# A change to a kernel

A Trainium2 kernel in raw Bass. Each change is traced through the code before it is run; then its result is given, and at the end why.

## The inputs

From the reference program:

~~~python
kernel_name = 'mk_vit_tower_cls_d1_tok_img1024_r4_c936fc'
~~~

The reference program's inputs, by name, type and shape:

~~~text
x: float32 [16, 3, 112, 112]
cls_tok: float32 [1, 1, 256]
L0_tok_W: float32 [256, 768]
L0_tok_b: float32 [256]
L0_attn_Wqkv: float32 [768, 256]
L0_attn_bqkv: float32 [768]
L0_attn_Wo: float32 [256, 256]
L0_attn_bo: float32 [256]
L0_ffn_w1: float32 [1024, 256]
L0_ffn_b1: float32 [1024]
L0_ffn_w2: float32 [256, 1024]
L0_ffn_b2: float32 [256]
~~~

## The kernel

This version passes the check below. Parts that the changes do not touch are left out, as marked.

~~~python
from contextlib import ExitStack
import concourse.bass as bass
from concourse import mybir
ALU = mybir.AluOpType
ACT = mybir.ActivationFunctionType
AX_X = mybir.AxisListType.X
F32 = mybir.dt.float32
F32R = mybir.dt.float32r
F16 = mybir.dt.float16
F8 = mybir.dt.float8e4
P = 128
IMAGES, TOKENS, D = 16, 50, 256
PATCHES = TOKENS - 1
TILE = 2 * TOKENS
TILES = IMAGES * TOKENS // TILE
PATCH_DIM = 768
KP = PATCH_DIM // P
KD = D // P
HEADS, HD = 16, 16
CHUNK = 3 * HD
QKV = HEADS * CHUNK
QUADS, QTOK = 4, 25
ROWS = QTOK * HEADS
# ... lines 24 to 27 left out
EXACT = 3
FF = 4 * D
KF = FF // P
EPS = 1e-5
SCALE = float(HD) ** -0.5
# ... lines 33 to 39 stand in the diff
    return (PB[b][1] - PB[b][0]) * P
def cols_of(b):
    return (PB[b][1] - PB[b][0]) * 2 * PATCHES
def piece(b, c):
    return slice(*CHUNKS[b][c])
def build(nc, xt0, xt1, xt2, wt, wqkvt, wot, w1t, w2t, columns, bqkv_rows, bo_rows, b2_rows, identity, v_rows, out):
    xt = [xt0, xt1, xt2]
    with ExitStack() as ctx:
        def sb(name, shape, dt=F32):
            return ctx.enter_context(nc.sbuf_tensor(name, shape, dt))
        def sem(name):
            return ctx.enter_context(nc.semaphore(name))
        def halves(name, shape):
            return sb(name + "_hi", shape, F32R), sb(name + "_lo", shape, F32R)
        x0_sb = sb("x0_sb", [P, KP, cols_of(0)])
        x1_sb = sb("x1_sb", [P, KP, cols_of(1)])
        x2_sb = sb("x2_sb", [P, KP, cols_of(2)])
        x_sb = [x0_sb, x1_sb, x2_sb]
        w_sb = sb("w_sb", [P, KP, D])
        wqkv_sb = sb("wqkv_sb", [P, KD, QKV])
# ... lines 60 to 65 stand in the diff
        cols = sb("cols", [P, 2 * KD + KF])
        tok_col, cls_col, b1_col = cols[:, 0:KD], cols[:, KD:2 * KD], cols[:, 2 * KD:]
        ident = sb("ident", [P, P])[:, :]
        bqkv_sb = sb("bqkv_sb", [P, QKV])
        bo_sb = sb("bo_sb", [P, D])
        b2_sb = sb("b2_sb", [P, D])
        b2_q = sb("b2_q", [P, D], F16)
        minus_half = sb("minus_half", [P, 1])
# ... lines 74 to 80 stand in the diff
        h1 = h0_bo
        stats = sb("stats", [P, 2, 2, 6])
        mv = sb("mv", [P, 2, 2, 2])
        var_eps = sb("var_eps", [P, 2, 2])
        rstd = sb("rstd", [P, 2, 2])
        shift_by = sb("shift_by", [P, 2, 2])
        xn2 = sb("xn2", [P, 2, D])
        qkv_sb = sb("qkv_sb", [P, 2, QKV])
# ... lines 89 to 91 left out
        shifted = sb("shifted", [P, 2, QH // 2, 2 * TOKENS])
        probs = sb("probs", [P, 2, QH // 2, P])
        probsT = sb("probsT", [P, 2, QH, TOKENS])
        att = sb("att", [P, 2, HEADS, 32])
        rsum = sb("rsum", [P, 2, HEADS])
# ... lines 97 to 104 stand in the diff
        psum = ctx.enter_context(nc.psum_tensor("psum", [P, 8, 512], F32))
        p_scores = psum[:, 0:2, :].rearrange("p b (g s) -> p b g s", s=SLOT)
        p_slots = psum[:, 0:2, :].rearrange("p b (g s) -> p (b g) s", s=SLOT)
        p_probsT = psum[:, 2:4, :]
        p_turn2 = psum[:, 3, 0:KD * P]
        p_att = psum[:, 4, :]
        p_wide = psum[:, 5:7, :]
# ... lines 112 to 128 stand in the diff
        ident_in = sem("ident_in")
        cols_in = sem("cols_in")
        bqkv_in = sem("bqkv_in")
        bo_in = sem("bo_in")
        b2_in = sem("b2_in")
        v_stored = sem("v_stored")
        v_in = [sem(f"v_in{s}") for s in range(2)]
# ... lines 136 to 142 stand in the diff
        pe_att_even = sem("pe_att_even")
        pe_att = sem("pe_att")
        pe_valsT = sem("pe_valsT")
        pe_proj = sem("pe_proj")
        pe_turn2 = sem("pe_turn2")
        pe_ff1 = sem("pe_ff1")
        pe_ff2 = sem("pe_ff2")
        dve_init = sem("dve_init")
# ... lines 151 to 159 stand in the diff
        qT_done = sem("qT_done")
        kT_done = sem("kT_done")
        max_done = sem("max_done")
        shifted_done = sem("shifted_done")
        att_turned = sem("att_turned")
        rsum_done = sem("rsum_done")
        valsT_done = sem("valsT_done")
        h1_done = sem("h1_done")
# ... lines 168 to 174 stand in the diff
        w2q_done = sem("w2q_done")
        hf_done = sem("hf_done")
        h0_done = sem("h0_done")
        probs_done = sem("probs_done")
        probsT_done = sem("probsT_done")
        xn2_done = sem("xn2_done")
        xn2T_hi_done = sem("xn2T_hi_done")
        hq_done = sem("hq_done")
        pool_init = sem("pool_init")
        zeros_done = sem("zeros_done")
        pads_done = sem("pads_done")
        w1_lo_done = sem("w1_lo_done")
        eps1_done = sem("eps1_done")
        rstd1_done = sem("rstd1_done")
        h0bo_done = sem("h0bo_done")
        vals_done = sem("vals_done")
        eps2_done = sem("eps2_done")
        rstd2_done = sem("rstd2_done")
# ... lines 193 to 201 stand in the diff
        def v_keys(s):
            rows = v_rows[s].rearrange("j n w -> (j n w)").rearrange("(u q e) -> q u e", q=2 * TOKENS, e=CHUNK)
            return rows[:, :, 2 * HD:]
        def by_quads(x, t):
            return x[:, :, t].rearrange("p k (j n) -> p k j n", j=QUADS)
        block = ctx.enter_context(nc.Block())
        @block.sync
        def _(sp):
            def load_w(c):
                kc = piece(0, c)
                sp.dma_start(w_sb[:, kc, :], wt[:, kc, :]).then_inc(w_in[c], 16)
# ... lines 213 to 222 stand in the diff
            sp.dma_start(bo_sb[:, :], bo_rows).then_inc(bo_in, 16)
            for c in range(len(CHUNKS[2])):
                load_x(2, c)
            sp.dma_start(wo_sb[:, :, :], wot).then_inc(wo_in, 16)
            sp.dma_start(b2_sb[:, :], b2_rows).then_inc(b2_in, 16)
            sp.dma_start(w1_sb[:, :, :], w1t).then_inc(w1_in, 16)
            sp.wait_ge(pool_init, 4)
            for t in range(TILES):
                s = t % 2
                sp.wait_ge(qkv_done, t + 1)
                if t >= 2:
                    sp.wait_ge(v_in[s], 16 * (t // 2))
                for j in range(QUADS):
                    sp.dma_start(v_rows[s, j], qkv_sb[32 * j:32 * j + QTOK, s]).then_inc(v_stored, 16)
                sp.wait_ge(v_stored, 16 * QUADS * (t + 1))
                if t >= 2:
                    sp.wait_ge(pe_att, t - 1)
                sp.dma_start(v_sb[LEAD:LEAD + 2 * TOKENS, s, :, 0:HD], v_keys(s)).then_inc(v_in[s], 16)
                if t == 1:
                    sp.dma_start(w2_sb[:, :, :], w2t).then_inc(w2_in, 16)
            for t in range(TILES):
                sp.wait_ge(out_done, t + 1)
                for j in range(QUADS):
                    first = t * TILE + j * QTOK
                    sp.dma_start(out[first:first + QTOK, :],
                                 out_sb[32 * j:32 * j + QTOK, t % 4]).then_inc(out_stored[t % 4], 16)
            for stored in out_stored:
                sp.wait_ge(stored, 16 * QUADS * (TILES // 4))
        @block.tensor
        def _(pe):
            def product(dst, lhsT, rhs, first, last):
                pe.matmul(dst, lhsT[0], rhs[0], start=first, stop=False)
                pe.matmul(dst, lhsT[0], rhs[1], start=False, stop=False)
                return pe.matmul(dst, lhsT[1], rhs[0], start=False, stop=last)
            def keep_busy(n, bank):
                for _ in range(n):
                    pe.matmul(psum[:, bank, 0:IDLE_N].rearrange("p (r n) -> p r n", n=P), idle_in[:, :],
                              idle_in[:, :].unsqueeze(1).to_broadcast([P, IDLE_N // P, P]), start=True, stop=True)
            def patch(b, m, ks):
                n = cols_of(b)
                dst = psum[:, patch_bank(b, m), 0:n]
                for k in ks:
                    c = [a for a, z in CHUNKS[b]].index(k) if k in [a for a, z in CHUNKS[b]] else None
                    if c is not None:
                        pe.wait_ge(x_in[b][c], 16)
# ... lines 268 to 296 stand in the diff
                    pe.wait_ge(probsT_done, 3)
                    pe.wait_ge(h0_done, t)
                else:
                    pe.wait_ge(probsT_done, 2 * (t - 3) + 1)
# ... lines 301 to 334 stand in the diff
                pe.wait_ge(kT_done, t + 1)
                if t == 0:
                    pe.wait_ge(dve_init, 1)
                else:
                    pe.wait_ge(shifted_done, 2 * t)
                for g in range(QH):
                    for j in range(QUADS):
                        a, b = j % 2, j // 2
                        last = pe.matmul(p_scores[64 * a:64 * a + TOKENS, b, g, 0:TOKENS],
                                         qT[32 * j:32 * j + HD, t % 2, TOKENS * g:TOKENS * (g + 1)],
                                         kT[32 * j:32 * j + HD, t % 2, LEAD + TOKENS * g:LEAD + TOKENS * (g + 1)],
                                         start=True, stop=True)
                last.then_inc(pe_scores, 1)
# ... lines 348 to 361 stand in the diff
                    last = pe.transpose(p_probsT[:, b, i * P:(i + 1) * P], probs[:, b, i, :], ident)
                last.then_inc(pe_probsT, 1)
            def attend(t, odd):
                if odd:
                    pe.wait_ge(pe_att_even, t + 1)
                else:
                    pe.wait_ge(v_in[t % 2], 16 * (t // 2 + 1))
                    pe.wait_ge(probsT_done, 2 * t + 2)
                    if t == 0:
                        pe.wait_ge(hf_done, KD + 1)
                        pe.wait_ge(pool_init, 4)
# ... lines 373 to 375 left out
                for i in range(QH // 2):
                    for j in range(QUADS):
                        g = 2 * i + odd
                        last = pe.matmul(p_att[32 * j:32 * j + 32, TOKENS * g:TOKENS * (g + 1)],
                                         v_sb[rows, t % 2, QH // 2 * j + i, :],
                                         probsT[rows, j // 2, 2 * i + j % 2, :], start=True, stop=True)
                last.then_inc(pe_att if odd else pe_att_even, 1)
# ... lines 383 to 394 stand in the diff
                last.then_inc(pe_valsT, 1)
            def project(t):
                if t == 0:
                    pe.wait_ge(wo_in, 16)
                pe.wait_ge(valsT_done, t + 1)
                for k in range(KD):
                    last = pe.matmul(p_proj, valsT[:, t % 2, k].rearrange("p j n -> p (j n)"), wo_sb[:, k, :],
                                     start=(k == 0), stop=(k == KD - 1))
                last.then_inc(pe_proj, 1)
# ... lines 404 to 413 stand in the diff
            def ff1(n, iteration):
# ... lines 415 to 436 stand in the diff
                return psum[:, t % 2, 0:D]
            def ff2(t, iteration):
                if t == 0:
                    pe.wait_ge(w2q_done, 1)
                pe.wait_ge(hq_done, KF * (batch_of(FB, t) + 1))
                pe.wait_ge(shifted_done, min(2 * TILES, 2 * iteration + 2))
                if t >= 2:
                    pe.wait_ge(ff16_done, t - 1)
                for k in range(KF):
                    last = pe.matmul(p_ff2(t), hq[:, k, t].rearrange("p j n -> p (j n)"), w2_q[:, k, :], start=(k == 0), stop=(k == KF - 1))
# ... lines 447 to 461 stand in the diff
            qkv(1, 1)
            scores(0)
            for a, z in CHUNKS[1][1:]:
                for m in range(KD):
                    patch(1, m, range(a, z))
# ... lines 467 to 491 stand in the diff
                    qkv(i + 1, 0)
                    if i >= 3:
# ... lines 494 to 506 stand in the diff
                if i + 1 == TILES:
                    ff2(0, i)
# ... lines 509 to 532 stand in the diff
            dve.memset(idle_in[:, :].bitcast(F32), 0.0).then_inc(idle_ready, 1)
            dve.memset(psum[:, 0:2, :].rearrange("p b n -> p (b n)"), 0.0).then_inc(dve_init, 1)
# ... lines 535 to 544 stand in the diff
                dve.bn_stats(stats[:, 0, t % 2], h0[:, t % 2]).then_inc(stats1_done, 1)
            def gather1(t):
                dve.wait_ge(stats1_done, t + 1)
                if t >= 2:
                    dve.wait_ge(rstd1_done, t - 1)
                dve.bn_aggr(mv[:, 0, t % 2], stats[:, 0, t % 2]).then_inc(mv1_done, 1)
            def scale_qkv(t):
# ... lines 552 to 558 left out
                dve.scalar_tensor_tensor(qkv_sb[:, t % 2].rearrange("p (n c) -> p n c", n=2),
                                         p_wide[:, :, 0:QKV // 2], rstd[:, 0, t % 2:t % 2 + 1],
                                         bqkv_sb[:, :].rearrange("p (n c) -> p n c", n=2),
                                         ALU.mult, ALU.add).then_inc(qkv_done, 1)
            def turn_q(t):
                dve.wait_ge(qkv_done, t + 1)
# ... lines 565 to 581 left out
            def shift(t, b):
# ... lines 583 to 588 left out
                dve.tensor_tensor(shifted[:, b].rearrange("p i (g s) -> p (i g) s", s=TOKENS),
                                  p_scores[:, b, :, 0:TOKENS], m, ALU.subtract).then_inc(shifted_done, 1)
# ... lines 591 to 598 left out
            def add_attention(t):
                dve.wait_ge(pe_proj, t + 1)
                dve.wait_ge(h0bo_done, t + 1)
                dve.tensor_tensor(h1[:, t], p_proj, h0_bo[:, t], ALU.add).then_inc(h1_done, 1)
            def measure2(t):
                dve.wait_ge(h1_done, t + 1)
                dve.bn_stats(stats[:, 1, t % 2], h1[:, t]).then_inc(stats2_done, 1)
            def gather2(t):
                dve.wait_ge(stats2_done, t + 1)
                if t >= 2:
# ... lines 609 to 617 stand in the diff
                    dve.wait_ge(b2q_done, 1)
                if t >= 2:
                    dve.wait_ge(out_done, t - 1)
                dve.tensor_tensor(ff16[:, t % 2], psum[:, t % 2, 0:D], b2_q[:, :],
                                  ALU.add).then_inc(ff16_done, 1)
# ... lines 623 to 629 stand in the diff
            gather1(1)
            scale_qkv(0)
            dve.wait_ge(pool_init, 3)
            turn_q(0)
            turn_k(0)
            scale_qkv(1)
            maxima(0)
            shift(0, 0)
            shift(0, 1)
            turn_q(1)
            turn_k(1)
            low_w1(0)
# ... lines 642 to 648 stand in the diff
            gather1(2)
            low_w1(1)
            scale_qkv(2)
            turn_q(2)
            turn_k(2)
            measure1(3)
            gather1(3)
# ... lines 656 to 662 stand in the diff
                    invert(i - 1)
                    if i + 2 < TILES:
                        measure1(i + 2)
                        gather1(i + 2)
                maxima(i)
# ... lines 668 to 674 left out
                    turn_q(i + 1)
                    turn_k(i + 1)
                if i == 2:
                    measure1(i + 2)
                    gather1(i + 2)
# ... lines 680 to 686 stand in the diff
            invert(TILES - 1)
            round_out(1)
# ... lines 689 to 696 stand in the diff
            def high(dst, src):
                return act.activation(dst, src, ACT.Copy)
            def embed(b, m):
                act.wait_ge(pe_patch, KD * b + m + 1)
                if b == 0 and m == 0:
                    act.wait_ge(cols_in, 16)
                if m == 0:
                    act.wait_ge(pads_done, b + 1)
                images = hf[b][:, m].rearrange("p (i s) -> p i s", s=2 * 32)
                patches = psum[:, patch_bank(b, m), 0:cols_of(b)].rearrange("p (i s) -> p i s", s=PATCHES)
# ... lines 707 to 716 stand in the diff
                    act.wait_ge(stats1_done, t - 1)
                    act.wait_ge(h0bo_done, t - 1)
                act.activation(h0[:, t % 2], p_h0(t), ACT.Copy).then_inc(h0_done, 1)
            def normalise2(t):
# ... lines 721 to 732 left out
            def copy_probs(t, b):
# ... lines 734 to 737 left out
                act.activation(probsT[:, b], p_probsT[:, b, :].rearrange("p (g s) -> p g s", s=SLOT)[:, :, 0:TOKENS],
                               ACT.Copy).then_inc(probsT_done, 1)
            def copy_vals(t):
                act.wait_ge(pe_valsT, t + 1)
                if t >= 2:
                    act.wait_ge(pe_proj, t - 1)
                turned = p_valsT.rearrange("p (k j n) -> p (k j) n", k=KD, n=32)[:, :, 0:QTOK]
                act.activation(valsT[:, t % 2].rearrange("p k j n -> p (k j) n")[:, :, 0:QTOK], turned,
                               ACT.Copy).then_inc(valsT_done, 1)
# ... lines 747 to 756 stand in the diff
                act.wait_ge(pe_ff1, n + 1)
                if n == 0:
                    act.wait_ge(pool_init, 5)
                act.activation(hq[:, m, a:b].rearrange("p t j n -> p (t j) n")[:, :, 0:QTOK],
# ... lines 761 to 773 stand in the diff
            embed(1, 1)
            copy_probs(0, 0)
            copy_probs(0, 1)
            act.wait_ge(w1_in, 16)
            high(w1_h[0][:, 0], w1_sb[:, 0]).then_inc(w1_hi_done, 1)
# ... lines 779 to 796 stand in the diff
                if i >= 3:
                    copy_vals(i - 1)
                exponentials(i, 0)
                exponentials(i, 1)
                copy_probs(i, 0)
# ... lines 802 to 822 stand in the diff
            for n in range(16, 24):
                relu(n)
        @block.gpsimd
        def _(pool):
            pool.memset(minus_half[:, :], -0.5)
            pool.memset(mean_by[:, :], 1.0 / D).then_inc(pool_init, 1)
            def fill_hf(b):
                pool.memset(hf[b], 0.0).then_inc(zeros_done, 1)
                if b == 0:
                    pool.wait_ge(cols_in, 16)
                pool.wait_ge(zeros_done, b + 1)
                for k in range(KD):
                    first = hf[b][:, k].rearrange("p (i s) -> p i s", s=2 * 32)[:, :, 0]
                    cls = pool.tensor_copy(first, cls_col[:, k:k + 1].to_broadcast([P, columns_of(b) // 64]))
                cls.then_inc(pads_done, 1)
            pool.memset(v_sb[:, :, :, :], 0.0).then_inc(pool_init, 1)
            pool.memset(kT[:, :, 0:LEAD], 0.0)
            pool.memset(probs[:, :, :, :], 0.0).then_inc(pool_init, 1)
# ... lines 841 to 843 left out
            fill_hf(2)
            pool.wait_ge(pool_init, 2)
            pool.memset(v_sb[:, :, :, HD:HD + 1], 1.0).then_inc(pool_init, 1)
            def low(dst, src, hi):
# ... lines 848 to 854 stand in the diff
                pool.tensor_scalar(var_eps[:, norm, s], mv[:, norm, t % 2, 1:2], EPS, 0.0,
                                   ALU.add, ALU.add).then_inc(eps_done, 1)
                pool.wait_ge(eps_done, t + 1)
                pool.tensor_tensor(rstd[:, norm, s], var_eps[:, norm, s], minus_half[:, :],
# ... lines 859 to 861 left out
                pool.wait_ge(rstd_done, t + 1)
                pool.tensor_scalar(shift_by[:, norm, s], mv[:, norm, t % 2, 0:1], rstd[:, norm, s], -1.0,
                                   ALU.mult, ALU.mult).then_inc(shift_done, 1)
            def norm1(t):
# ... lines 866 to 877 stand in the diff
                scale_of(1, t, mv2_done, eps2_done, rstd2_done, shift2_done)
            def add_bo(t):
                if t == 0:
                    pool.wait_ge(bo_in, 16)
                pool.wait_ge(h0_done, t + 1)
                pool.tensor_tensor(h0_bo[:, t], h0[:, t % 2], bo_sb[:, :], ALU.add).then_inc(h0bo_done, 1)
# ... lines 884 to 889 left out
            def finish(t):
# ... lines 891 to 893 left out
                pool.tensor_tensor(out_sb[:, t % 4], ff16[:, t % 2], h1[:, t], ALU.add).then_inc(out_done, 1)
# ... lines 895 to 898 left out
            for k in range(KD):
                low_wqkv(k)
            pool.memset(hq[:, :, :, :, :].rearrange("p m t j n -> p (m t j n)").bitcast(F32), 0.0).then_inc(pool_init, 1)
            for i in range(TILES):
# ... lines 903 to 916 stand in the diff
            finish(1)
            norm2(TILES - 1)
            for t in range(2, TILES):
                finish(t)
def kernel(x, cls_tok, L0_tok_W, L0_tok_b, L0_attn_Wqkv, L0_attn_bqkv, L0_attn_Wo, L0_attn_bo,
# ... lines 922 to 933 left out
    patches = (np.asarray(x).reshape(IMAGES, 3, side, 16, side, 16).transpose(1, 3, 5, 0, 2, 4)
               .reshape(KP, P, IMAGES * PATCHES).transpose(1, 0, 2))
    arrays = {f"xt{b}": np.ascontiguousarray(patches[:, :, 2 * PATCHES * s:2 * PATCHES * e])
              for b, (s, e) in enumerate(PB)}
    arrays.update({
        "wt": blocks(np.asarray(L0_tok_W).T),
        "wqkvt": blocks(np.asarray(L0_attn_Wqkv).T),
# ... lines 941 to 952 left out
    v_rows = nc.dram_tensor("v_rows", (2, QUADS, QTOK, QKV), F32, kind="Internal").ap()
    out = nc.dram_tensor("out_0", (IMAGES * TOKENS, D), F32, kind="ExternalOutput").ap()
    build(nc, *args, v_rows, out)
    r = run(nc, [{f"in_{n}": a for n, a in arrays.items()}], core_ids=[0])
    return r.results[0]["out_0"].reshape(IMAGES, TOKENS, D)
~~~

## The check

Each version is built for the chip and then run in the instruction-level simulator with its race detector on. The run must end, and the outputs must be finite and agree with the reference within bounds. A version can fail by a data race, a semaphore race, a deadlock, NaN or inf, wrong values, a read of memory that it has not written, or a refusal by the build. The simulator fills memory that was never written with NaN and refuses most reads of bytes that still belong to an earlier tile.

## Change 1, to the kernel above

~~~diff
--- before.py
+++ after.py
@@ -33,7 +33,8 @@
 CHUNKS = [[(0, 2), (2, 4), (4, 5), (5, 6)], [(0, 2), (2, 4), (4, 6)], [(0, 2), (2, 4), (4, 6)]]
 CHUNKS_BEFORE = [0, 4, 7]
 PB = [(0, 2), (2, 5), (5, 8)]
-FB = [(0, 3), (3, 6), (6, 8)]
+FB = [(0, 2), (2, 5), (5, 8)]
+EXACT_FF = 0
 def batch_of(batches, t):
     return [n for n, (a, b) in enumerate(batches) if a <= t < b][0]
 def columns_of(b):
@@ -60,6 +61,7 @@
         w1_sb = sb("w1_sb", [P, KD, FF])
         w2_sb = sb("w2_sb", [P, KF, D])
         wo_sb = sb("wo_sb", [P, KD, D])
+        wqkv_c = sb("wqkv_c", [P, KD, QKV])
         wqkv_h = halves("wqkv", [P, KD, QKV])
         w1_h = halves("w1", [P, KD, FF])
         w2_q = sb("w2_q", [P, KF, D], F8)
@@ -74,7 +76,6 @@
         idle_in = sb("idle_in", [P, P], F32R)
         mean_by = sb("mean_by", [P, P])
         hf = [sb(f"hf{b}", [P, KD, columns_of(b)])[:, :, :] for b in range(3)]
-        hfc = [sb(f"hfc{b}", [P, KD, columns_of(b)])[:, :, :] for b in range(3)]
         hf_h = [None, halves("hf1", [P, KD, columns_of(1)]), halves("hf2", [P, KD, columns_of(2)])]
         h0 = sb("h0", [P, 2, D])
         h0_bo = sb("h0_bo", [P, TILES, D])
@@ -97,8 +98,8 @@
         rmax = sb("rmax", [P, 2, QH])
         vals = sb("vals", [P, 2, HEADS, HD])
         valsT = sb("valsT", [P, 2, KD, QUADS, 32])
-        xn2T_h = halves("xn2T", [P, KD, FB[-1][0], TILE])
-        xn2T_last = sb("xn2T_last", [P, KD, TILES - FB[-1][0], TILE])
+        xn2T = sb("xn2T", [P, KD, FB[EXACT_FF][1], TILE])
+        xn2T_h = halves("xn2T", [P, KD, TILES - FB[EXACT_FF][1], TILE])
         hq = sb("hq", [P, KF, TILES, QUADS, 32], F8)
         out_sb = x1_sb[:, :, :].rearrange("p k n -> p (k n)")[:, 0:4 * D].rearrange("p (s d) -> p s d", s=4)
         ff16 = x2_sb[:, 0, 0:D].bitcast(F16).rearrange("p (s d) -> p s d", s=2)
@@ -112,17 +113,16 @@
         p_valsT = psum[:, 7, 0:KD * P]
         p_proj = psum[:, 7, 0:D]
         def patch_bank(b, m):
-            return ((5, 6), (4, 7), (5, 6))[b][m]
+            return ((5, 6), (4, 7), (7, 5))[b][m]
         def p_h0(t):
-            return psum[:, (7, 4, 3)[t] if t < 3 else 2, 0:D]
-        def p_mean(b):
-            return psum[:, 3 if b == 0 else 7, 0:columns_of(b)]
+            return psum[:, (2, 3, 3)[t] if t < 3 else 2, 0:D]
+        p_wmean = psum[:, 2:4, 0:QKV // 2]
         def quads(x, t, k):
             b = batch_of(PB, t)
             return x[b][:, k, P * (t - PB[b][0]):P * (t - PB[b][0] + 1)]
         x_in = [[sem(f"x{b}_in{c}") for c in range(len(CHUNKS[b]))] for b in range(3)]
         w_in = [sem(f"w_in{c}") for c in range(len(CHUNKS[0]))]
-        wqkv_in = sem("wqkv_in")
+        wqkv_in = [sem(f"wqkv_in{k}") for k in range(KD)]
         wo_in = sem("wo_in")
         w1_in = sem("w1_in")
         w2_in = sem("w2_in")
@@ -136,7 +136,7 @@
         out_stored = [sem(f"out_stored{s}") for s in range(4)]
         pe_patch = sem("pe_patch")
         pe_h0 = sem("pe_h0")
-        pe_mean = sem("pe_mean")
+        pe_wmean = sem("pe_wmean")
         pe_qkv = sem("pe_qkv")
         pe_scores = sem("pe_scores")
         pe_probsT = sem("pe_probsT")
@@ -151,9 +151,9 @@
         idle_ready = sem("idle_ready")
         b2q_done = sem("b2q_done")
         wqkv_lo_done = sem("wqkv_lo_done")
-        hfc_done = sem("hfc_done")
-        hfc_hi_done = sem("hfc_hi_done")
-        hfc_lo_done = sem("hfc_lo_done")
+        wqkv_c_done = sem("wqkv_c_done")
+        hf_hi_done = sem("hf_hi_done")
+        hf_lo_done = sem("hf_lo_done")
         stats1_done = sem("stats1_done")
         mv1_done = sem("mv1_done")
         qkv_done = sem("qkv_done")
@@ -168,7 +168,7 @@
         stats2_done = sem("stats2_done")
         mv2_done = sem("mv2_done")
         xn2T_done = sem("xn2T_done")
-        xn2T_last_done = sem("xn2T_last_done")
+        xn2T_lo_done = sem("xn2T_lo_done")
         ff16_done = sem("ff16_done")
         wqkv_hi_done = sem("wqkv_hi_done")
         w1_hi_done = sem("w1_hi_done")
@@ -193,9 +193,12 @@
         shift2_done = sem("shift2_done")
         out_done = sem("out_done")
         ff1_order = [(f, m) for f in range(len(FB)) for m in range(KF)]
-        ff1_at = {5: [0, 1], 6: [3, 4], 7: [6, 7]}
-        ff1_mid = {5: [2], 6: [5]}
+        ff1_at = {4: [0, 1], 5: [3, 4], 6: [6, 7], 7: [8, 9]}
+        ff1_mid = {4: [2], 5: [5], 6: []}
         ff1_bank = [0, 1, 0, 0, 1, 0, 0, 1] + [n % 2 for n in range(8, KF * len(FB))]
+        def xn2T_out(t):
+            n = FB[EXACT_FF][1]
+            return (xn2T_done, t + 1) if t < n else (xn2T_lo_done, t - n + 1)
         def ff1_drained(n):
             same = [p for p in range(n) if ff1_bank[p] == ff1_bank[n]]
             return same[-1] + 1 if same else 0
@@ -213,10 +216,11 @@
             def load_x(b, c):
                 kc = piece(b, c)
                 sp.dma_start(x_sb[b][:, kc, :], xt[b][:, kc, :]).then_inc(x_in[b][c], 16)
+            for k in range(KD):
+                sp.dma_start(wqkv_sb[:, k, :], wqkvt[:, k, :]).then_inc(wqkv_in[k], 16)
             for c in range(len(CHUNKS[0])):
                 load_w(c)
                 load_x(0, c)
-            sp.dma_start(wqkv_sb[:, :, :], wqkvt).then_inc(wqkv_in, 16)
             sp.dma_start(bqkv_sb[:, :], bqkv_rows).then_inc(bqkv_in, 16)
             for c in range(len(CHUNKS[1])):
                 load_x(1, c)
@@ -268,29 +272,30 @@
                         if b == 0:
                             pe.wait_ge(w_in[c], 16)
                     if k == 0 and b == 1:
-                        pe.wait_ge(h0_done, 2)
+                        pe.wait_ge(dve_init, 2)
                     if k == 0 and b == 2:
-                        pe.wait_ge(qkv_done, 2 + m)
+                        if m == 0:
+                            pe.wait_ge(hf_done, 2 * KD)
+                        else:
+                            pe.wait_ge(qkv_done, 4)
                     last = pe.matmul(dst, w_sb[:, k, m * P:(m + 1) * P], x_sb[b][:, k, :],
                                      start=(k == 0), stop=(k == KP - 1))
                     if k == KP - 1:
                         last.then_inc(pe_patch, 1)
-            def mean_of(b):
-                pe.wait_ge(hf_done, KD * (b + 1))
-                if b == 0:
-                    pe.wait_ge(pool_init, 1)
-                elif b == 2:
-                    pe.wait_ge(h1_done, 1)
-                for k in range(KD):
-                    last = pe.matmul(p_mean(b), mean_by[:, :], hf[b][:, k, :], start=(k == 0), stop=(k == KD - 1))
-                last.then_inc(pe_mean, 1)
+            def means_of_weights(k):
+                pe.wait_ge(wqkv_in[k], 16)
+                pe.wait_ge(pool_init, 1)
+                for n in range(2):
+                    last = pe.matmul(p_wmean[:, n], mean_by[:, :], wqkv_sb[:, k, n * QKV // 2:(n + 1) * QKV // 2],
+                                     start=(k == 0), stop=(k == KD - 1))
+                if k == KD - 1:
+                    last.then_inc(pe_wmean, 1)
             def turn_h0(t):
                 b = batch_of(PB, t)
                 pe.wait_ge(hf_done, KD * (b + 1))
-                if t == 0:
+                if t <= 1:
+                    pe.wait_ge(wqkv_c_done, KD)
                     pe.wait_ge(ident_in, 16)
-                elif t == 1:
-                    pe.wait_ge(dve_init, 2)
                 elif t == 2:
                     pe.wait_ge(probsT_done, 2)
                 elif t <= 4:
@@ -301,34 +306,30 @@
                 for k in range(KD):
                     last = pe.transpose(p_h0(t)[:, k * P:(k + 1) * P], quads(hf, t, k), ident)
                 last.then_inc(pe_h0, 1)
-            def qkv(t, n, first=0):
+            def qkv(t, n):
                 b = batch_of(PB, t)
-                if n == first:
+                if n == 0:
                     if t < EXACT:
-                        pe.wait_ge(hfc_done, KD * (b + 1))
-                        if t == 0:
-                            pe.wait_ge(wqkv_in, 16)
-                            pe.wait_ge(hf_done, KD)
+                        pe.wait_ge(hf_done, KD * (b + 1))
+                        pe.wait_ge(wqkv_c_done, KD)
                     else:
-                        pe.wait_ge(hfc_lo_done, KD * b)
+                        pe.wait_ge(hf_lo_done, KD * b)
                         pe.wait_ge(wqkv_lo_done, KD)
                     if t >= 1:
                         pe.wait_ge(qkv_done, t)
-                    if t >= 3:
+                    if t == 4:
                         pe.wait_ge(hf_done, 3 * KD)
-                if t == 2 and n == 0:
-                    pe.wait_ge(hf_done, 2 * KD + 1)
                 if t - 1 in ff1_at:
                     pe.wait_ge(hq_done, ff1_at[t - 1][n] + 1)
                 part = slice(n * QKV // 2, (n + 1) * QKV // 2)
                 for k in range(KD):
                     if t < EXACT:
-                        last = pe.matmul(p_wide[:, n, 0:QKV // 2], quads(hfc, t, k), wqkv_sb[:, k, part],
+                        last = pe.matmul(p_wide[:, n, 0:QKV // 2], quads(hf, t, k), wqkv_c[:, k, part],
                                          start=(k == 0), stop=(k == KD - 1))
                     else:
                         last = product(p_wide[:, n, 0:QKV // 2], [quads([h and h[half] for h in hf_h], t, k) for half in range(2)],
                                        [w[:, k, part] for w in wqkv_h], k == 0, k == KD - 1)
-                if n != first:
+                if n == 1:
                     last.then_inc(pe_qkv, 1)
             def scores(t):
                 pe.wait_ge(qT_done, t + 1)
@@ -348,14 +349,15 @@
             def turn_probs(t, b):
                 pe.wait_ge(probs_done, 2 * t + b + 1)
                 if b == 0:
-                    if t >= 2:
-                        pe.wait_ge(h0_done, min(TILES, t + 3))
+                    if t != 1:
+                        pe.wait_ge(h0_done, {0: 1, 2: 5, 3: 5}.get(t, min(TILES, t + 3)))
                 else:
-                    pe.wait_ge(hfc_done, KD)
+                    if t == 0:
+                        pe.wait_ge(h0_done, 2)
                     if t == 1:
                         pe.wait_ge(h0_done, 3)
                     if t >= 3:
-                        pe.wait_ge(xn2T_done, t - 2)
+                        pe.wait_ge(*xn2T_out(t - 3))
                 if t >= 1:
                     pe.wait_ge(probsT_done, 2 * t - 1 + b)
                 for i in range(QH // 2):
@@ -383,12 +385,10 @@
             def turn_vals(t):
                 pe.wait_ge(vals_done, t + 1)
                 if t == 0:
-                    pe.wait_ge(hfc_done, 2 * KD)
+                    pe.wait_ge(hf_done, 2 * KD + 1)
                     pe.wait_ge(pool_init, 4)
                 else:
                     pe.wait_ge(h1_done, t)
-                    if t == 1:
-                        pe.wait_ge(hfc_done, 3 * KD)
                 for k in range(KD):
                     heads = vals[:, t % 2, 8 * k:8 * k + 8, :].rearrange("p c d -> p (c d)")
                     last = pe.transpose(p_valsT[:, k * P:(k + 1) * P], heads, ident)
@@ -404,10 +404,8 @@
             def turn2(t):
                 pe.wait_ge(xn2_done, t + 1)
                 pe.wait_ge(probsT_done, 2 * min(TILES, t + 3))
-                if t > FB[-1][0]:
-                    pe.wait_ge(xn2T_last_done, t - FB[-1][0])
-                elif t >= 1:
-                    pe.wait_ge(xn2T_done, t)
+                if t >= 1:
+                    pe.wait_ge(*xn2T_out(t - 1))
                 for k in range(KD):
                     last = pe.transpose(p_turn2[:, k * P:(k + 1) * P], xn2[:, t % 2, k * P:(k + 1) * P], ident)
                 last.then_inc(pe_turn2, 1)
@@ -415,22 +413,22 @@
                 f, m = ff1_order[n]
                 a, b = FB[f]
                 if n == 0:
+                    pe.wait_ge(w1_in, 16)
+                elif n == KF:
                     pe.wait_ge(w1_lo_done, KD)
-                if f == len(FB) - 1:
-                    pe.wait_ge(xn2T_last_done, b - a)
-                else:
-                    pe.wait_ge(xn2T_done, b)
+                pe.wait_ge(*xn2T_out(b - 1))
                 pe.wait_ge(qkv_done, min(TILES, iteration + 1))
                 if ff1_drained(n):
                     pe.wait_ge(hq_done, ff1_drained(n))
                 for k in range(KD):
                     dst = p_wide[:, ff1_bank[n], 0:(b - a) * TILE]
-                    if f == len(FB) - 1:
+                    if f == EXACT_FF:
                         last = pe.matmul(dst, w1_sb[:, k, m * P:(m + 1) * P],
-                                         xn2T_last[:, k].rearrange("p t n -> p (t n)"), start=(k == 0), stop=(k == KD - 1))
+                                         xn2T[:, k].rearrange("p t n -> p (t n)"), start=(k == 0), stop=(k == KD - 1))
                     else:
+                        a0 = FB[EXACT_FF][1]
                         last = product(dst, [w[:, k, m * P:(m + 1) * P] for w in w1_h],
-                                       [x[:, k, a:b].rearrange("p t n -> p (t n)") for x in xn2T_h],
+                                       [x[:, k, a - a0:b - a0].rearrange("p t n -> p (t n)") for x in xn2T_h],
                                        k == 0, k == KD - 1)
                 last.then_inc(pe_ff1, 1)
             def p_ff2(t):
@@ -447,15 +445,16 @@
                 last.then_inc(pe_ff2, 1)
             pe.wait_ge(idle_ready, 1)
             keep_busy(12, 7)
+            for k in range(KD):
+                means_of_weights(k)
             for a, z in CHUNKS[0]:
                 for m in range(KD):
                     patch(0, m, range(a, z))
             keep_busy(8, 7)
-            mean_of(0)
             turn_h0(0)
-            turn_h0(1)
             qkv(0, 0)
             qkv(0, 1)
+            turn_h0(1)
             for m in range(KD):
                 patch(1, m, range(*CHUNKS[1][0]))
             qkv(1, 0)
@@ -467,25 +466,24 @@
             turn_probs(0, 0)
             turn_probs(0, 1)
             scores(1)
-            mean_of(1)
+            turn_h0(2)
+            patch(2, 0, range(KP))
             attend(0, 0)
             attend(0, 1)
-            turn_h0(2)
-            patch(2, 0, range(KP))
-            qkv(2, 1, 1)
-            qkv(2, 0, 1)
+            qkv(2, 0)
+            qkv(2, 1)
             turn_probs(1, 0)
             turn_probs(1, 1)
             turn_vals(0)
             turn_h0(3)
-            patch(2, 1, range(KP))
             project(0)
             attend(1, 0)
+            turn_h0(4)
             attend(1, 1)
-            turn_h0(4)
-            mean_of(2)
             for i in range(2, TILES):
                 scores(i)
+                if i == 3:
+                    turn_h0(5)
                 if i + 1 < TILES:
                     for n in ff1_at.get(i, []):
                         ff1(n, i)
@@ -494,13 +492,15 @@
                         turn_vals(i - 1)
                     qkv(i + 1, 1)
                 else:
-                    ff1(6, i)
+                    ff1(ff1_at[i][0], i)
                     turn_vals(i - 1)
-                    ff1(7, i)
+                    ff1(ff1_at[i][1], i)
                 turn_probs(i, 0)
                 turn_probs(i, 1)
                 if i == 2:
+                    patch(2, 1, range(0, KP // 2))
                     turn_vals(i - 1)
+                    patch(2, 1, range(KP // 2, KP))
                 project(i - 1)
                 for n in ff1_mid.get(i, []):
                     ff1(n, i + 1)
@@ -509,24 +509,24 @@
                 attend(i, 0)
                 turn2(i - 2)
                 attend(i, 1)
-                if i + 3 < TILES:
+                if 3 <= i < TILES - 3:
                     turn_h0(i + 3)
-            ff1(8, TILES)
-            ff1(9, TILES)
             ff1(10, TILES)
+            ff1(11, TILES)
+            ff1(12, TILES)
             turn_vals(TILES - 1)
             ff2(1, TILES)
             turn2(TILES - 2)
             project(TILES - 1)
-            for n in range(11, 16):
+            for n in range(13, 16):
                 ff1(n, TILES)
             ff2(2, TILES)
+            ff2(3, TILES)
+            ff2(4, TILES)
             turn2(TILES - 1)
-            for t in range(3, 6):
-                ff2(t, TILES)
             for n in range(16, 24):
                 ff1(n, TILES)
-            for t in range(6, TILES):
+            for t in range(5, TILES):
                 ff2(t, TILES)
         @block.vector
         def _(dve):
@@ -535,10 +535,21 @@
             dve.memset(p_att, 1.0).then_inc(dve_init, 1)
             def low(dst, src, hi):
                 return dve.tensor_tensor(dst, src, hi, ALU.subtract)
-            def centre(b):
-                dve.wait_ge(pe_mean, b + 1)
-                for m in range(KD):
-                    low(hfc[b][:, m], hf[b][:, m], p_mean(b)).then_inc(hfc_done, 1)
+            def centre_weights(k):
+                dve.wait_ge(pe_wmean, 1)
+                dve.tensor_tensor(wqkv_c[:, k].rearrange("p (n c) -> p n c", n=2),
+                                  wqkv_sb[:, k].rearrange("p (n c) -> p n c", n=2), p_wmean,
+                                  ALU.subtract).then_inc(wqkv_c_done, 1)
+            def embed(m):
+                dve.wait_ge(pe_patch, m + 1)
+                dve.wait_ge(cols_in, 16)
+                dve.wait_ge(pads_done, 1)
+                images = hf[0][:, m].rearrange("p (i s) -> p i s", s=2 * 32)
+                patches = psum[:, patch_bank(0, m), 0:cols_of(0)].rearrange("p (i s) -> p i s", s=PATCHES)
+                by = tok_col[:, m:m + 1]
+                dve.tensor_scalar(images[:, :, 1:QTOK], patches[:, :, 0:QTOK - 1], by, None, ALU.add)
+                dve.tensor_scalar(images[:, :, 32:32 + QTOK], patches[:, :, QTOK - 1:], by, None,
+                                  ALU.add).then_inc(hf_done, 1)
             def measure1(t):
                 dve.wait_ge(pe_h0, t + 1)
                 dve.wait_ge(h0_done, t + 1)
@@ -609,9 +620,10 @@
                     dve.wait_ge(shift2_done, t - 1)
                 dve.bn_aggr(mv[:, 1, t % 2], stats[:, 1, t % 2]).then_inc(mv2_done, 1)
             def low_turned2(t):
-                dve.wait_ge(xn2T_hi_done, t + 1)
-                low(by_quads(xn2T_h[1], t), p_turn2.rearrange("p (k j n) -> p k j n", k=KD, n=32)[:, :, :, 0:QTOK],
-                    by_quads(xn2T_h[0], t).bitcast(F32)).then_inc(xn2T_done, 1)
+                n = t - FB[EXACT_FF][1]
+                dve.wait_ge(xn2T_hi_done, n + 1)
+                low(by_quads(xn2T_h[1], n), p_turn2.rearrange("p (k j n) -> p k j n", k=KD, n=32)[:, :, :, 0:QTOK],
+                    by_quads(xn2T_h[0], n).bitcast(F32)).then_inc(xn2T_lo_done, 1)
             def round_out(t):
                 dve.wait_ge(pe_ff2, t + 1)
                 if t == 0:
@@ -623,7 +635,9 @@
             def low_w1(k):
                 dve.wait_ge(w1_hi_done, k + 1)
                 low(w1_h[1][:, k], w1_sb[:, k], w1_h[0][:, k].bitcast(F32)).then_inc(w1_lo_done, 1)
-            centre(0)
+            for k in range(KD):
+                centre_weights(k)
+            embed(1)
             measure1(0)
             gather1(0)
             measure1(1)
@@ -642,7 +656,6 @@
             maxima(1)
             shift(1, 0)
             shift(1, 1)
-            centre(1)
             turn_att(0)
             invert(0)
             measure1(2)
@@ -656,7 +669,6 @@
             add_attention(0)
             measure2(0)
             gather2(0)
-            centre(2)
             for i in range(2, TILES):
                 if i >= 3:
                     turn_att(i - 1)
@@ -680,7 +692,7 @@
                 add_attention(i - 1)
                 measure2(i - 1)
                 gather2(i - 1)
-                if i < 2 + FB[-1][0]:
+                if i - 2 >= FB[EXACT_FF][1]:
                     low_turned2(i - 2)
             round_out(0)
             turn_att(TILES - 1)
@@ -689,8 +701,11 @@
             add_attention(TILES - 1)
             measure2(TILES - 1)
             gather2(TILES - 1)
-            round_out(2)
-            for t in range(3, TILES):
+            low_turned2(TILES - 2)
+            for t in range(2, 5):
+                round_out(t)
+            low_turned2(TILES - 1)
+            for t in range(5, TILES):
                 round_out(t)
         @block.scalar
         def _(act):
@@ -707,10 +722,10 @@
                 act.activation(images[:, :, 1:QTOK], patches[:, :, 0:QTOK - 1], ACT.Identity, bias=tok_col[:, m:m + 1])
                 act.activation(images[:, :, 32:32 + QTOK], patches[:, :, QTOK - 1:], ACT.Identity,
                                bias=tok_col[:, m:m + 1]).then_inc(hf_done, 1)
-            def high_centred(b):
+            def high_tokens(b):
                 first = max(EXACT - PB[b][0], 0) * P
-                act.wait_ge(hfc_done, KD * (b + 1))
-                high(hf_h[b][0][:, :, first:], hfc[b][:, :, first:]).then_inc(hfc_hi_done, 1)
+                act.wait_ge(hf_done, KD * (b + 1))
+                high(hf_h[b][0][:, :, first:], hf[b][:, :, first:]).then_inc(hf_hi_done, 1)
             def keep_h0(t):
                 act.wait_ge(pe_h0, t + 1)
                 if t >= 2:
@@ -747,10 +762,11 @@
             def high_turned2(t):
                 act.wait_ge(pe_turn2, t + 1)
                 turned = p_turn2.rearrange("p (k j n) -> p k j n", k=KD, n=32)[:, :, :, 0:QTOK]
-                if t < FB[-1][0]:
-                    high(by_quads(xn2T_h[0], t), turned).then_inc(xn2T_hi_done, 1)
+                n = t - FB[EXACT_FF][1]
+                if n < 0:
+                    act.activation(by_quads(xn2T, t), turned, ACT.Copy).then_inc(xn2T_done, 1)
                 else:
-                    act.activation(by_quads(xn2T_last, t - FB[-1][0]), turned, ACT.Copy).then_inc(xn2T_last_done, 1)
+                    high(by_quads(xn2T_h[0], n), turned).then_inc(xn2T_hi_done, 1)
             def relu(n):
                 f, m = ff1_order[n]
                 a, b = FB[f]
@@ -761,13 +777,12 @@
                                p_wide[:, ff1_bank[n], 0:(b - a) * TILE].rearrange("p (q n) -> p q n", n=QTOK), ACT.Relu, bias=b1_col[:, m:m + 1], saturate=False).then_inc(hq_done, 1)
             act.dma_start(cols[:, :], columns).then_inc(cols_in, 16)
             act.dma_start(ident, identity).then_inc(ident_in, 16)
-            for m in range(KD):
-                embed(0, m)
+            embed(0, 0)
             keep_h0(0)
             keep_h0(1)
-            act.wait_ge(wqkv_in, 16)
+            act.wait_ge(wqkv_c_done, KD)
             for k in range(KD):
-                high(wqkv_h[0][:, k], wqkv_sb[:, k]).then_inc(wqkv_hi_done, 1)
+                high(wqkv_h[0][:, k], wqkv_c[:, k]).then_inc(wqkv_hi_done, 1)
             exponentials(0, 0)
             exponentials(0, 1)
             embed(1, 0)
@@ -779,18 +794,20 @@
             exponentials(1, 0)
             exponentials(1, 1)
             keep_h0(2)
-            high_centred(1)
+            high_tokens(1)
             embed(2, 0)
             high(w1_h[0][:, 1], w1_sb[:, 1]).then_inc(w1_hi_done, 1)
             copy_probs(1, 0)
             copy_probs(1, 1)
             copy_vals(0)
             keep_h0(3)
-            embed(2, 1)
             act.wait_ge(b2_in, 16)
             act.activation(b2_q[:, :], b2_sb[:, :], ACT.Copy).then_inc(b2q_done, 1)
             keep_h0(4)
             for i in range(2, TILES):
+                if i == 3:
+                    keep_h0(5)
+                    high_tokens(2)
                 normalise2(i - 2)
                 for n in ff1_at.get(i, []):
                     relu(n)
@@ -802,21 +819,21 @@
                 copy_probs(i, 1)
                 if i == 2:
                     copy_vals(i - 1)
-                    high_centred(2)
+                    embed(2, 1)
                 for n in ff1_mid.get(i, []):
                     relu(n)
                 high_turned2(i - 2)
-                if i + 3 < TILES:
+                if 3 <= i < TILES - 3:
                     keep_h0(i + 3)
                 if i == 3:
                     act.wait_ge(w2_in, 16)
                     act.activation(w2_q[:, :, :], w2_sb[:, :, :], ACT.Copy, saturate=False).then_inc(w2q_done, 1)
-            for n in range(8, 11):
+            for n in range(10, 13):
                 relu(n)
             normalise2(TILES - 2)
             copy_vals(TILES - 1)
             high_turned2(TILES - 2)
-            for n in range(11, 16):
+            for n in range(13, 16):
                 relu(n)
             normalise2(TILES - 1)
             high_turned2(TILES - 1)
@@ -848,7 +865,7 @@
                 return pool.tensor_tensor(dst, src, hi, ALU.subtract)
             def low_wqkv(k):
                 pool.wait_ge(wqkv_hi_done, k + 1)
-                low(wqkv_h[1][:, k], wqkv_sb[:, k], wqkv_h[0][:, k].bitcast(F32)).then_inc(wqkv_lo_done, 1)
+                low(wqkv_h[1][:, k], wqkv_c[:, k], wqkv_h[0][:, k].bitcast(F32)).then_inc(wqkv_lo_done, 1)
             def scale_of(norm, t, mv_done, eps_done, rstd_done, shift_done):
                 s = slice(t % 2, t % 2 + 1)
                 pool.wait_ge(mv_done, t + 1)
@@ -866,12 +883,12 @@
                 if t >= 2:
                     pool.wait_ge(qkv_done, t - 1)
                 scale_of(0, t, mv1_done, eps1_done, rstd1_done, None)
-            def low_centred(b):
+            def low_tokens(b):
                 first = max(EXACT - PB[b][0], 0) * P
-                pool.wait_ge(hfc_hi_done, b)
+                pool.wait_ge(hf_hi_done, b)
                 for m in range(KD):
-                    low(hf_h[b][1][:, m, first:], hfc[b][:, m, first:],
-                        hf_h[b][0][:, m, first:].bitcast(F32)).then_inc(hfc_lo_done, 1)
+                    low(hf_h[b][1][:, m, first:], hf[b][:, m, first:],
+                        hf_h[b][0][:, m, first:].bitcast(F32)).then_inc(hf_lo_done, 1)
             def norm2(t):
                 if t >= 2:
                     pool.wait_ge(xn2_done, t - 1)
@@ -903,14 +920,14 @@
                 if i == 0:
                     norm1(2)
                     add_bo(2)
-                    low_centred(1)
+                    low_tokens(1)
                 else:
                     divide(i - 1)
                     if i + 2 < TILES:
                         norm1(i + 2)
                         add_bo(i + 2)
                     if i == 3:
-                        low_centred(2)
+                        low_tokens(2)
                     norm2(i - 1)
             divide(TILES - 1)
             finish(0)
~~~

### Trace

1. Hunks in order.
 - FB becomes (0,2),(2,5),(5,8), with EXACT_FF = 0.
 - `wqkv_c` is added and `hfc` removed; `xn2T` holds 2 tiles and `xn2T_h` 6.
 - Patch banks for b=2 become (7,5); `p_h0` uses banks 2,3,3, then 2; `p_wmean` takes banks 2-3.
 - Semaphores: `wqkv_in` is split per k; `pe_wmean`, `wqkv_c_done`, `hf_hi_done`, `hf_lo_done` and `xn2T_lo_done` are new.
 - The ff1 tables and `xn2T_out` change; the wqkv loads go first.
 - PE: patch waits, `means_of_weights`, `turn_h0`, `qkv`, `turn_probs`, `turn_vals`, `turn2`, `ff1` and the issue order.
 - DVE: `centre_weights`, `embed(1)`, `low_turned2`, the tail.
 - ACT: `high_tokens`, `high_turned2`, moved embeds and `keep_h0`. Pool: lows read `wqkv_c` and `hf`.

2. Space and shapes. `hfc` held 2·(256+384+384)·4 = 8192 bytes per partition; `wqkv_c` needs 2·768·4 = 6144. The xn2T family stays at 1600+9600. `xn2T`, `xn2T_hi` and `xn2T_lo` are distinct names. Use falls by 2048 bytes.

3. Algebra. Subtracting the column mean of W from W equals centring the tokens before the product. `mean_by` is 1/D and both k blocks accumulate, start at k=0 and stop at k=1, in separate banks 2 and 3, 384 columns each. Padded token columns of hf are zero, as their centred form was. The result is unchanged but for rounding.

4. Start-up. PE waits `wqkv_in[k]` and `pool_init` 1, then signals `pe_wmean`. DVE waits for it, which carries both weight loads, reads banks 2-3 with one PSUM and one SBUF input, and signals `wqkv_c_done` twice. Does `turn_h0(0)` overwrite bank 2 early? It waits `wqkv_c_done` KD; `turn_h0(1)` in bank 3 does the same. ACT waits 2 before its highs, and Pool follows through `wqkv_hi_done`. Every reader of `wqkv_c` has its writer ahead of it.

5. `hf_done` now has two incrementing engines. Could ACT's `embed(0,0)` plus `embed(1,0)` reach 2 without DVE's `embed(1)`? `embed(1,0)` needs `pe_patch` 3, hence `patch(1,0)`, which PE issues after `turn_h0(0)` waited `hf_done` 2. So the first two increments are exactly those of hf[0], in either order, and no wait asks for 1. DVE's embed waits `pe_patch` 2, `cols_in` and `pads_done` 1; its operands have 24 and 25 tokens on each side. `qkv(0,·)` rewrites banks 5 and 6 only after `hf_done` 2.

6. Banks 4 and 7. `patch(1,·)` waits `dve_init` 2, past the `p_att` memset; bank 7 held only PE's idle matmuls. The removed `h0_done` 2 guarded h0 tiles in banks 7 and 4, which have moved. `patch(2,0)` takes bank 7 after `hf_done` 4, so ACT has read `patch(1,1)`. `attend(0,0)` takes bank 4 after `hf_done` 3. `turn_vals(0)` takes bank 7 after `hf_done` 5, which is `embed(2,0)`.

7. Bank 5. `patch(2,1)` runs in the i=2 trip after `qkv(3,·)` and waits `qkv_done` 4, meaning `scale_qkv(3)` has read. `turn_vals(1)` between its halves uses bank 7, so the open accumulation group survives. Next on bank 5 is `qkv(4,0)`, which waits `hf_done` 6 for t == 4. ff16 aliases `x2_sb`, yet its first write follows `pe_ff2`, later on PE. That bank is ordered.

8. Banks 2 and 3 in the middle. `turn_probs(0,0)` waits `h0_done` 1 and `turn_probs(0,1)` waits 2. `turn_h0(2)` in bank 3 waits `probsT_done` 2, and `turn_probs(1,1)` waits `h0_done` 3. `turn_h0(3)` and `turn_h0(4)` wait `probsT_done` 3 and `h0_done` 3, 4; `turn_probs(2,0)` waits `h0_done` 5.
 Suspect: at i=3 `turn_h0(5)` writes bank 2, then `turn_probs(3,0)` waits only `h0_done` 5; can it overwrite before `keep_h0(5)` reads? It also waits `probs_done` 7. DVE at i=3 runs `measure1(5)`, with `wait_ge(h0_done, t + 1)` = 6, before `maxima(3)` and the shifts that feed ACT's exponentials. ACT itself issues `keep_h0(5)` before `exponentials(3,0)`, and the Trainium skill gives ScalarE a strict FIFO queue. The chain orders the read first. For t=4 the wait is 7, and for t≥5 it is 8.

9. Can the move of `turn_h0(5)` deadlock? It needs `hf_done` 6, from `embed(2,1)` at the end of ACT's i=2, fed by `patch(2,1)` in PE's i=2. `keep_h0(5)` needs `stats1_done` 4 and `h0bo_done` 4, from `measure1(3)` and Pool's i=1. `low_tokens(2)` at Pool i=3 precedes `qkv(5)`, which waits `hf_lo_done` 4. `qkv(3)` waits 2, and its slice 128:256 is covered since first = 128. DVE's internals of the i=2 body are partly left out; the printed calls leave no cycle.

10. ff1 trips. ff1(0,4): `w1_in`, `xn2T_done` 2 from `turn2(1)` at i=3, `qkv_done` 5. `qkv(5,·)` waits `hq_done` 1 and 2. ff1(2) waits `qkv_done` 6 and `hq_done` 1; ff1(3) drains 3; ff1(5) drains 4; ff1(6) drains 6; `qkv(7,·)` waits 7 and 8. ff1(8,7) asks `w1_lo_done` 2 and `xn2T_lo_done` 3, from `low_turned2(4)` at i=6; it drains 7, and ff1(9) drains 8. Slices `a-a0` are 0:3 and 3:6 of six tiles. ff2(0) needs `hq_done` 8.

11. `xn2T_out` and bank 3. `turn_probs(3,1)` waits `xn2T_done` 1, `turn_probs(5,1)` waits `xn2T_lo_done` 1, and DVE's low follows ACT's high, so both readers are finished. `turn2(2)` uses `xn2T_done` 2, `turn2(3)` lo 1. Counts match one ACT increment for tiles 0-1 and one DVE increment for the rest.

12. Tail. PE runs ff1 10-12, `turn_vals(7)`, ff2(1), `turn2(6)` (lo 4 from i=7), `project(7)`, ff1 13-15, ff2 2-4, `turn2(7)`. ACT's relus and normalises follow the same order. DVE finishes `low_turned2(6)` (hi 5) before `round_out(2..4)`; ff2(4) waits `ff16_done` 3. `round_out(4)` waits `out_done` 3, i.e. `finish(2)`, behind `norm2(7)`, which depends on `gather2(7)`, earlier on DVE. `turn2(7)` needs lo 5, already issued. Then `low_turned2(7)`, ff1 16-23 (lo 6), ff2 5-7. Nothing closes a loop.

13. Weighing. No printed line leaves an access unordered or a count unreachable. The riskiest new access is `turn_probs(3,0)` over `turn_h0(5)` in bank 2, closed by `measure1(5)`'s `h0_done` 6 ahead of the shifts. Residual doubt lies in the shared `hf_done` and the left-out lines. The forecast is a pass.

Verdict before the run: it passes the check (chance of passing: 86 in 100).

### Result

The version passed the check.

## Why change 1 passed

A near version deadlocked:

~~~text
DeadlockException: Deadlock detected!
simulate(): machine quiescent with 8 timeline(s) still parked — deadlock:
  Core 0: PE is stuck at I-945 (EventSemaphore, just before kernel.py:364): xn2T_done (Sem164) is 2 and must be >= 3. Everything found on this core that adds to it has run; ACT I-1916 (Activation, kernel.py:767) is the last in program order.
  Core 0: SP is stuck at I-135 (EventSemaphore, just before kernel.py:240): qkv_done (Sem153) is 7 and must be >= 8. DVE I-1724 (TensorScalarPtr, kernel.py:570) would add 1, but comes 16 instructions after I-1698, where DVE is stuck.
[cut]
~~~

From that version to this one:

~~~diff
--- before.py
+++ after.py
@@ -358,5 +358,5 @@
                         pe.wait_ge(h0_done, 3)
                     if t >= 3:
-                        pe.wait_ge(xn2T_done, t - 2)
+                        pe.wait_ge(*xn2T_out(t - 3))
                 if t >= 1:
                     pe.wait_ge(probsT_done, 2 * t - 1 + b)
~~~

Before the change `low_turned2` raised `xn2T_done` for tiles 0 to 5, so `xn2T_done, t - 2`, at most 5, was always reachable. The new `FB` with `EXACT_FF = 0` makes only tiles 0 and 1 exact. For them ACT's `high_turned2` raises `xn2T_done`, twice in all. Tiles 2 to 7 raise `xn2T_lo_done` from DVE.

The easiest place to break was therefore the reuse of bank 3 by `turn_probs(t, 1)`. `pe.wait_ge(*xn2T_out(t - 3))` keeps it right: t = 3 and 4 ask `xn2T_done` 1 and 2, while t = 5, 6 and 7 ask `xn2T_lo_done` 1, 2 and 3. Each follows the last read of that tile in bank 3: for tiles 0 and 1 ACT's copy is the only read, and for the others `low_turned2` first waits for ACT's high part.

The near version kept `t - 2`. At t = 5 it asks for 3, and the message says PE is stuck because `xn2T_done (Sem164) is 2 and must be >= 3`, with every increment found already run. The last is an ACT activation, likely the exact branch of `high_turned2`. SP waiting on `qkv_done`, and DVE stuck ahead of the next increment, are likely consequences.

The deciding rule comes from the code and the message: a wait must not ask for more than its semaphore's increments can supply.

The trace in hindsight. The forecast was right. Step 11 decided it: it ran `turn_probs(3,1)` to `xn2T_done` 1 and `turn_probs(5,1)` to `xn2T_lo_done` 1, and matched the counts to one ACT increment for tiles 0-1 and one DVE increment for the rest.

Step 9 rested partly on left-out DVE lines, which it said; step 8's link from the shifts to the exponentials lies in lines not printed. The pass settles for the simulator the residual doubt over the shared `hf_done` and over a cycle through the moved `turn_h0(5)`. A chip run is not run.

To carry over. When a change splits a per-tile completion count between two semaphores raised by different engines, recompute every wait on the old name for the first tile past the split, including waits that only guard reuse of a PSUM bank.
